# A change to a kernel

A Trainium2 kernel in Tile for eight cores. Each change is traced through the code before it is run; then its result is given, and at the end why.

## The inputs

From the reference program:

~~~python
kernel_name = 'mk_flamingo_gated_d1_seqx_r4_88210a'
~~~

The reference program's inputs, by name, type and shape, before any split over the cores:

~~~text
x: bfloat16 [4, 512, 512]
ctx_1024: bfloat16 [4, 512, 256]
g_xattn: bfloat16 [1]
g_ffn: bfloat16 [1]
L0_xattn_in_proj_w: bfloat16 [512, 256]
L0_xattn_conv_w: bfloat16 [512, 4]
L0_xattn_conv_b: bfloat16 [512]
L0_xattn_x_proj_w: bfloat16 [48, 512]
L0_xattn_dt_proj_w: bfloat16 [512, 16]
L0_xattn_dt_proj_b: bfloat16 [512]
L0_xattn_A_log: bfloat16 [512, 16]
L0_xattn_D: bfloat16 [512]
L0_ffn_gate_w: bfloat16 [8, 512]
L0_ffn_wd: bfloat16 [8, 128, 512]
L0_ffn_bd: bfloat16 [8, 128]
L0_ffn_wu: bfloat16 [8, 512, 128]
L0_ffn_bu: bfloat16 [8, 512]
L0_ffn_ws_d: bfloat16 [128, 512]
L0_ffn_bs_d: bfloat16 [128]
L0_ffn_ws_u: bfloat16 [512, 128]
L0_ffn_bs_u: bfloat16 [512]
~~~

## The kernel

This version passes the check below. Lines that stand in the diff are not repeated here, as marked.

~~~python
import concourse.bass as bass
from concourse import mybir
from concourse.masks import make_identity
from concourse.libnrt import (
    PhysicalAddress,
    get_dma_mask_from_physical,
    logical_to_physical_core_id,
    TRN2_NUM_CORES_PER_NODE as NODE,
)
from concourse.kernels.custom_comms.operand import DstId, remote_transfer
AF = mybir.ActivationFunctionType
ALU = mybir.AluOpType
f32 = mybir.dt.float32
bf = mybir.dt.bfloat16
POOL = mybir.EngineType.Pool
P = 128
L = 512
NS = 16
TC = 256
NCH = L // TC
NB = TC // P
GRP = 4
def input_shard_spec():
    return {
        "x": (("core_a", "core_b"), None, None),
        "ctx_1024": (("core_a", "core_b"), None, None),
        "L0_xattn_dt_proj_w": ("hbm", None),
        "L0_xattn_dt_proj_b": ("hbm",),
        "L0_xattn_A_log": ("hbm", None),
        "L0_xattn_D": ("hbm",),
    }
def _engines(src, dst, want, taken=0):
    free = get_dma_mask_from_physical(src, dst) & ~taken
    es = [e for e in range(16) if free >> e & 1][:want]
    assert len(es) == want
    return sum(1 << e for e in es)
def kernel(tc, ins, outs):
    nc = tc.nc
    out = outs[0]
    x, ctx = ins["x"], ins["ctx_1024"]
    V, S, G, T = nc.vector, nc.scalar, nc.gpsimd, nc.tensor
    groups = [list(range(8))]
    pid = nc.sync.partition_id()
    par = pid % 2
    own = par * 256
    oth = 256 - own
    pidall = pid
    from contextlib import ExitStack
    with ExitStack() as es:
# ... lines 50 to 65 stand in the diff
        make_identity(nc, ident[:])
        xs = []
        for a in range(4):
            xs_ = cst.tile([P, 4 + L], bf, name=f"xs{a}")
            G.memset(xs_[:, 0:4], 0.0)
            xs.append(xs_)
        mhalf = cst.tile([P, 1], f32, name="mhalf")
        G.memset(mhalf[:], -0.5)
        W = ins["L0_xattn_in_proj_w"]
        CW = ins["L0_xattn_conv_w"]
        CB = ins["L0_xattn_conv_b"]
        XP = ins["L0_xattn_x_proj_w"]
        junk = cst.tile([P, 2], f32, name="junk")
        S.activation(out=junk[:], in_=wz[:, 0:2], func=AF.Exp)
        pids = nc.scalar.partition_id()
        pars = pids % 2
        owns = pars * 256
        oths = 256 - owns
        cws, cbs = [], []
        for i, o in enumerate((owns, oths)):
            cw = cst.tile([P, 2, 4], bf, name=f"cw{i}")
            nc.scalar.dma_start(out=cw[:], in_=CW[bass.ds(o, 256), :].rearrange("(a p) k -> p a k", p=P))
            cws.append(cw)
        ctxT = cst.tile([P, 2, L], bf, name="ctxT")
        nc.sync.dma_start_transpose(out=ctxT[:], in_=ctx[0])
        WTs = []
        for i, o in enumerate((own, oth)):
            w_ = cst.tile([P, 2, 256], bf, name=f"WT{i}")
            nc.sync.dma_start_transpose(out=w_[:], in_=W[bass.ds(o, 256), :])
            WTs.append(w_)
        gts = cst.tile([P, 2], bf, name="gts")
        dtw = cst.tile([P, 2, 16], bf, name="dtw")
        nc.gpsimd.dma_start(out=dtw[:], in_=ins["L0_xattn_dt_proj_w"][:].rearrange("(a p) r -> p a r", p=P))
        alog = cst.tile([P, 2, NS], bf, name="alog")
        nc.gpsimd.dma_start(out=alog[:], in_=ins["L0_xattn_A_log"][:].rearrange("(a p) n -> p a n", p=P))
        dtb = cst.tile([P, 2], bf, name="dtb")
        nc.gpsimd.dma_start(out=dtb[:], in_=ins["L0_xattn_dt_proj_b"][:].rearrange("(a p) -> p a", p=P))
        dsk = cst.tile([P, 2], bf, name="dsk")
        nc.gpsimd.dma_start(out=dsk[:], in_=ins["L0_xattn_D"][:].rearrange("(a p) -> p a", p=P))
        for i, o in enumerate((own, oth)):
            cb = cst.tile([P, 2], bf, name=f"cb{i}")
            nc.sync.dma_start(out=cb[:], in_=CB[bass.ds(o, 256)].rearrange("(a p) -> p a", p=P))
            cbs.append(cb)
        xp = cst.tile([48, 2, 256], bf, name="xp")
        for i, o in enumerate((own, oth)):
            nc.sync.dma_start(out=xp[:, i, :], in_=XP[:, bass.ds(o, 256)])
        xz = cst.tile([P, 2, 512], bf, name="xz")
        nc.sync.dma_start(out=gts[:, 0:1], in_=ins["g_xattn"][:].unsqueeze(0).to_broadcast([P, 1]))
# ... lines 114 to 120 stand in the diff
        warmup(10)
        aexp = cst.tile([P, 2, NS], f32, name="aexp")
        S.activation(out=aexp[:], in_=alog[:], func=AF.Exp)
        nA = cst.tile([P, 2, NS], f32, name="nA")
        S.activation(out=junk[:], in_=wz[:, 0:2], func=AF.Silu)
        nc.scalar.dma_start(out=xz[:], in_=x[0, bass.ds(owns, 256), :].rearrange("(a p) l -> p a l", p=P))
        cdg = []
        for a in range(4):
            cd_ = cst.tile([P, 4, P], bf, name=f"cdg{a}")
            eng = V if a < 2 else G
            eng.tensor_tensor(
                out=cd_[:],
                in0=ident[:].unsqueeze(1).to_broadcast([P, 4, P]),
                in1=cws[a // 2][:, a % 2, :].unsqueeze(2).to_broadcast([P, 4, P]),
                op=ALU.mult,
            )
            cdg.append(cd_)
        cbf = cst.tile([P, 4], f32, name="cbf")
        for i in range(2):
            G.tensor_copy(out=cbf[:, 2 * i : 2 * i + 2], in_=cbs[i][:])
        dtbf = cst.tile([P, 2], f32, name="dtbf")
        G.tensor_copy(out=dtbf[:], in_=dtb[:])
        G.tensor_scalar(out=nA[:], in0=aexp[:], scalar1=-1.0, scalar2=None, op0=ALU.mult)
        ddiag = cst.tile([P, 2, P], bf, name="ddiag")
        G.tensor_tensor(
            out=ddiag[:],
            in0=ident[:].unsqueeze(1).to_broadcast([P, 2, P]),
# ... lines 148 to 153 stand in the diff
            pw = ftile([16, 256], bf)
            for a in range(2):
                T.transpose(pw[:, a * P : (a + 1) * P], dtw[:, a, :], ident[:])
            V.tensor_copy(out=dtwT[:], in_=pw[:])
            px = ftile([P, 4, 48], bf)
            for a in range(4):
                T.transpose(px[:, a, :], xp[:, a // 2, (a % 2) * P : (a % 2 + 1) * P], ident[0:48, 0:48])
            V.tensor_copy(out=xpT[:], in_=px[:])
# ... lines 162 to 168 stand in the diff
        def ln_stats(src, tagn):
            st = wk.tile([P, 6], f32, name="st", tag=tagn + "s")
            V.bn_stats(out=st[:], in_=src)
            mv = wk.tile([P, 2], f32, name="mv", tag=tagn + "m")
            V.bn_aggr(out=mv[:], in_=st[:])
            ve = wk.tile([P, 1], f32, name="ve", tag=tagn + "e")
            V.tensor_scalar(out=ve[:], in0=mv[:, 1:2], scalar1=1e-5, scalar2=None, op0=ALU.add)
            rs = wk.tile([P, 1], f32, name="rs", tag=tagn + "r")
            G.tensor_tensor(out=rs[:], in0=ve[:], in1=mhalf[:], op=ALU.pow)
            nb = wk.tile([P, 1], f32, name="nb", tag=tagn + "n")
            V.scalar_tensor_tensor(out=nb[:], in0=mv[:, 0:1], scalar=-1.0, in1=rs[:], op0=ALU.mult, op1=ALU.mult)
            return rs, nb, mv
        u = [cst.tile([P, L], bf, name=f"u{a}") for a in range(4)]
        def in_proj(a):
            pp = ftile([P, L])
            for k in range(2):
# ... lines 185 to 199 stand in the diff
            for a in range(2):
                st = wk.tile([P, 6], f32, name="zs")
                V.bn_stats(out=st[:], in_=xz[:, a, :])
                zst[a] = [st]
            for a in range(2):
                mv = wk.tile([P, 2], f32, name="zm")
                V.bn_aggr(out=mv[:], in_=zst[a][0][:])
                zst[a].append(mv)
            for a in range(2):
                ve = wk.tile([P, 1], f32, name="ze")
                V.tensor_scalar(out=ve[:], in0=zst[a][1][:, 1:2], scalar1=1e-5, scalar2=None, op0=ALU.add)
                rs = wk.tile([P, 1], f32, name="zr")
                G.tensor_tensor(out=rs[:], in0=ve[:], in1=mhalf[:], op=ALU.pow)
                zst[a].append(rs)
        def zstat_b():
            for a in range(2):
                nb = wk.tile([P, 1], f32, name="zn")
                V.scalar_tensor_tensor(out=nb[:], in0=zst[a][1][:, 0:1], scalar=-1.0, in1=zst[a][2][:], op0=ALU.mult, op1=ALU.mult)
                zst[a] = (zst[a][2], nb, None)
        def zsilu(a):
            rs, nb, _ = zst[a]
            S.activation(out=sz[:, a, :], in_=xz[:, a, :], func=AF.Silu, scale=rs[:, 0:1], bias=nb[:, 0:1])
        in_proj(0)
        in_proj(1)
        conv(0)
        in_proj(2)
        wtrans()
        zstat_a()
        conv(1)
        in_proj(3)
        wprod(0)
        wprod(1)
        zstat_b()
        zsilu(0)
        conv(2)
        proj(0)
        zsilu(1)
        conv(3)
        proj(1)
        proj(2)
        proj(3)
        S.activation(out=tg[:], in_=gts[:], func=AF.Tanh)
        for k in range(4):
            T.matmul(pC[:], xpT[:, k, 32:48], u[k][:], start=(k == 0), stop=(k == 3))
        delta = [cst.tile([P, L], f32, name=f"delta{a}") for a in range(2)]
# ... lines 245 to 251 stand in the diff
        nc.sync.dma_start(out=cd[:], in_=cs[:])
        Cb = [[cst.tile([P, GRP, TC], bf, name=f"Cb{c}{g}") for g in range(NS // GRP)] for c in range(NCH)]
        def cload(c, g):
            nc.sync.dma_start(
                out=Cb[c][g][:],
                in_=cd[g * GRP : (g + 1) * GRP, c * TC : (c + 1) * TC].unsqueeze(0).to_broadcast([P, GRP, TC]),
            )
        for g in range(NS // GRP):
            cload(0, g)
        bt = cst.tile([P, L // P, NS, 2], bf, name="bt")
        pB = ftile([P, L // P, NS])
        for tb in range(L // P):
            for k in range(4):
# ... lines 265 to 272 stand in the diff
                op=ALU.mult,
# ... lines 274 to 279 stand in the diff
            for tb in range(L // P):
                T.transpose(pq[:, tb, :], du[a][:, tb * P : (tb + 1) * P], ident[:])
            (V.tensor_copy if a == 0 else S.copy)(out=duT[a][:], in_=pq[:])
        mk_du(0)
        nc.sync.dma_start_transpose(out=wdT[:, :, 0:1024], in_=ins["L0_ffn_wd"][:].rearrange("e b d -> (e b) d"))
        nc.sync.dma_start_transpose(out=wdT[:, :, 1024:1152], in_=ins["L0_ffn_ws_d"][:])
        nc.sync.dma_start_transpose(out=wuT[:, :, 0:4096], in_=ins["L0_ffn_wu"][:].rearrange("e d b -> (e d) b"))
        nc.sync.dma_start_transpose(out=wuT[:, :, 4096:4608], in_=ins["L0_ffn_ws_u"][:])
        for g in range(NS // GRP):
            cload(1, g)
        xr = cst.tile([P, NCH, 512], bf, name="xr")
        nc.sync.dma_start(
            out=xr[:],
# ... lines 293 to 332 stand in the diff
                    tb = c * NB + j
                    T.matmul(
                        py[:, j, a * P : (a + 1) * P],
                        u[a][:, tb * P : (tb + 1) * P],
                        ddiag[:, a, :],
                        start=(a == 0 and j == 0),
# ... lines 339 to 390 stand in the diff
                out=hcs[c, a, g][:, i0 : i0 + n, :],
                in0=hs[c, a, g][:, i0 : i0 + n, :],
                in1=Cb[c][g][:, i0 : i0 + n, :],
                op=ALU.mult,
            )
        def reduce(k, i0=0, n=GRP):
            c, a, g = units[k]
            fin = a == 1 and g == NS // GRP - 1
            for i in range(i0, i0 + n):
                for j in range(NB):
                    T.matmul(
                        pys[c][:, j, a * P : (a + 1) * P],
                        hcs[c, a, g][:, i, j * P : (j + 1) * P],
                        ident[:],
                        start=False,
                        stop=(fin and i == GRP - 1 and j == NB - 1),
                    )
        def gate_y(c):
            yg = wk.tile([P, NB, 256], bf, name="yg")
            V.tensor_tensor(out=yg[:], in0=pys[c][:], in1=szT[:, c * NB : (c + 1) * NB, :], op=ALU.mult)
            return yg
        def exchange(c, yg):
            rx, sem = rxs[c], cc.sems[c]
            if True:
                for arm in tc.SwitchCoreId([POOL], n=4 * NODE):
                    me = arm.logical % 8
                    first = arm.logical - me
                    base = me - me % 2
                    tr, taken = [], 0
                    for j in range(2):
                        ph = logical_to_physical_core_id(first + base + j, arm.node_id_4, trn_type="TRN2")
                        pa = PhysicalAddress.from_phys(ph)
                        m = _engines(arm.pa.phys, ph, 8, taken)
                        taken |= m
                        tr.append(
                            remote_transfer(
                                dst_ids=[DstId(rid=pa.rid, pnc=pa.pnc)],
                                dma_engine_mask=m,
                                remote_sem=sem.sem,
                                src=yg[:, j, :],
                                dst=rx[:, (me % 2) * 256 : (me % 2 + 1) * 256],
                            )
                        )
                    cc.remote_dma_fused(tr)
# ... lines 435 to 450 stand in the diff
                st = wk.tile([P, 6], f32, name="fs")
                V.bn_stats(out=st[:], in_=f.x2[:])
                f.mv = wk.tile([P, 2], f32, name="fm")
                V.bn_aggr(out=f.mv[:], in_=st[:])
                ve = wk.tile([P, 1], f32, name="fe")
# ... lines 456 to 470 stand in the diff
                f.xn = wk.tile([P, 512], bf, name="xn")
                w = 256 if f.tail else 512
                S.activation(out=f.xn[:, 0:w], in_=f.x2[:, 0:w], func=AF.Identity, scale=f.rs[:, 0:1], bias=nb[:, 0:1])
                if f.tail:
                    V.tensor_scalar(out=f.xn[:, 256:512], in0=f.x2[:, 256:512], scalar1=f.rs[:, 0:1], scalar2=nb[:, 0:1], op0=ALU.mult, op1=ALU.add)
            def normT(f):
                pT = ftile([P, 4, P], bf)
                for k in range(4):
                    T.transpose(pT[:, k, :], f.xn[:, k * P : (k + 1) * P], ident[:])
                f.xnT = [wk.tile([P, 2, P], bf, name=f"xnT{q}") for q in range(2)]
                for q in range(2):
                    if f.tail and q == 1:
# ... lines 483 to 499 stand in the diff
                V.tensor_scalar(out=f.tnh[:], in0=f.tnh[:], scalar1=1.0, scalar2=0.5, op0=ALU.add, op1=ALU.mult)
# ... lines 501 to 508 stand in the diff
                if not f.tail:
                    f.bias(g)
                for i, e in enumerate(range(g * 4, min(g * 4 + 4, 9))):
                    for k in range(4):
                        T.matmul(
                            f.ph[g][:, i, :],
                            wdT[:, k, e * P : (e + 1) * P],
                            f.xnT[k // 2][:, k % 2, :],
                            start=False,
                            stop=(k == 3 and e in (3, 7, 8)),
                        )
# ... lines 520 to 528 stand in the diff
                    T.matmul(pbc[:, i, :], sel[:, g * 4 + i, :], f.cT[:], start=True, stop=True)
                if f.tail:
                    f.pbc[g] = pbc
                else:
                    f.pbc[g] = wk.tile([P, 4, P], bf, name=f"cbT{g}")
                    S.copy(out=f.pbc[g][:], in_=pbc[:])
            def scale(f, g):
# ... lines 536 to 553 stand in the diff
            R, sem = Rs[i], cc.sems[NCH + i]
            for arm in tc.SwitchCoreId([POOL], n=4 * NODE):
                me = arm.logical % 8
                first = arm.logical - me
                ph = logical_to_physical_core_id(first, arm.node_id_4, trn_type="TRN2")
                pa = PhysicalAddress.from_phys(ph)
                cc.remote_dma_fused(
                    [
                        remote_transfer(
                            dst_ids=[DstId(rid=pa.rid, pnc=pa.pnc)],
                            dma_engine_mask=_engines(arm.pa.phys, ph, 8),
                            remote_sem=sem.sem,
                            src=fo[:],
                            dst=R[:, me, :],
                        )
                    ]
                )
        def collect(i):
            c, q, w = pieces[i]
            R, sem = Rs[i], cc.sems[NCH + i]
            for arm in tc.SwitchCoreId([POOL], n=4 * NODE):
                if arm.logical % 8 == 0:
                    cc.wait_inc(sem, 64, acquire=[R[:]])
            with tc.If(pid == 0):
                ov = out.rearrange("b (c h t) d -> c h t b d", c=NCH, h=2)
                rv = R[:].rearrange("p (b h) d -> h p b d", h=2)
                for hh in range(2):
                    nc.sync.dma_start(out=ov[c, hh, :, :, q * w : (q + 1) * w], in_=rv[hh])
        pieces = [(0, 0, 512), (1, 0, 256), (1, 1, 256)]
# ... lines 583 to 682 stand in the diff
        f1.spread(1)
        f1.gelu(1)
        f1.scale(0)
        f1.down(2)
        f1.gelu(2)
        f1.scale(1)
        collect(0)
        f1.up_start(2)
        f1.up(0, (0, 1, 2, 3))
        f1.up(1, (0, 1, 2, 3))
        f1.up(0, (8, 4, 5, 6, 7), True)
        f1.result(0)
        gather(1, f1.fo[0])
        f1.up(1, (8, 4, 5, 6, 7), True)
        f1.result(1)
        gather(2, f1.fo[1])
        collect(1)
        collect(2)
~~~

## The check

Each version is built for the chip and then run in the instruction-level simulator with its race detector on. The run must end, and the outputs must be finite and agree with the reference within bounds. A version can fail by a data race, a semaphore race, a deadlock, NaN or inf, wrong values, a read of memory that it has not written, or a refusal by the build. The simulator fills memory that was never written with NaN and refuses most reads of bytes that still belong to an earlier tile. Tile gives a tile its slot at its first write; tiles of one tag take their slots in the order in which the code first writes them, while other ready work may be reordered; a deadlock over slots is found when the kernel is built.

## Change 1, to the kernel above

~~~diff
--- before.py
+++ after.py
@@ -50,16 +50,17 @@
         cst = es.enter_context(tc.sbuf_pool(name="cst", bufs=1))
         wk = es.enter_context(tc.sbuf_pool(name="wk", bufs=2))
         hp = es.enter_context(tc.sbuf_pool(name="hp", bufs=11))
-        atp = es.enter_context(tc.sbuf_pool(name="atp", bufs=20))
         hcp = es.enter_context(tc.sbuf_pool(name="hcp", bufs=6))
-        psB = es.enter_context(tc.psum_pool(name="psB", bufs=3))
+        psB = es.enter_context(tc.psum_pool(name="psB", bufs=2))
         psY = es.enter_context(tc.psum_pool(name="psY", bufs=2))
-        psF = es.enter_context(tc.psum_pool(name="psF", bufs=3))
+        psF = es.enter_context(tc.psum_pool(name="psF", bufs=2))
         es.enter_context(tc.manual_schedule())
         def ftile(shape, dtype=f32):
             return psF.tile(shape, dtype, name="f", tag="f")
         def btile(shape, dtype=f32):
             return psB.tile(shape, dtype, name="pb", tag="pb")
+        def ytile(shape, dtype=f32):
+            return psY.tile(shape, dtype, name="py", tag="py")
         wz = cst.tile([P, 512], bf, name="wz")
         V.memset(wz[:], 0.0)
         ident = cst.tile([P, P], bf, name="ident")
@@ -114,7 +115,7 @@
         nc.sync.dma_start(out=gts[:, 1:2], in_=ins["g_ffn"][:].unsqueeze(0).to_broadcast([P, 1]))
         wdT = cst.tile([P, 4, 1152], bf, name="wdT")
         wuT = cst.tile([P, 1, 4608], bf, name="wuT")
-        warm = psY.tile([P, 512], f32, name="py")
+        warm = ytile([P, 512])
         def warmup(k):
             for _ in range(k):
                 T.matmul(warm[:], wz[:, 0:P], wz[:], start=True, stop=True)
@@ -148,6 +149,13 @@
             in1=dsk[:].unsqueeze(2).to_broadcast([P, 2, P]),
             op=ALU.mult,
         )
+        sel = cst.tile([9, 9, P], bf, name="sel")
+        G.tensor_copy(out=sel[:], in_=ident[0:9, 0:9].unsqueeze(2).to_broadcast([9, 9, P]))
+        onesb = cst.tile([P, P], bf, name="onesb")
+        G.memset(onesb[:], 1.0)
+        atb = [cst.tile([P, GRP, TC], f32, name=f"at{i}") for i in range(4)]
+        for at in atb:
+            G.memset(at[:, :, 0:1], 0.0)
         dtwT = cst.tile([16, 256], bf, name="dtwT")
         xpT = cst.tile([P, 4, 48], bf, name="xpT")
         def wtrans():
@@ -162,7 +170,7 @@
         tg = cst.tile([P, 2], f32, name="tg")
         WdT = cst.tile([P, 4, 256], bf, name="WdT")
         def wprod(i):
-            pv = psY.tile([P, 2, 256], f32, name="py")
+            pv = ftile([P, 2, 256])
             for a in range(2):
                 T.matmul(pv[:, a, :], xp[0:16, i, a * P : (a + 1) * P], dtwT[:], start=True, stop=True)
             (S.copy if i == 0 else V.tensor_copy)(out=WdT[:, 2 * i : 2 * i + 2, :], in_=pv[:])
@@ -185,15 +193,15 @@
                 T.matmul(pp[:], WTs[a // 2][:, k, (a % 2) * P : (a % 2 + 1) * P], ctxT[:, k, :], start=(k == 0), stop=(k == 1))
             V.tensor_copy(out=xs[a][:, 4:], in_=pp[:])
         def conv(a):
-            pc = ftile([P, L])
+            pc = ytile([P, L])
             for k in range(4):
                 T.matmul(pc[:], cdg[a][:, k, :], xs[a][:, 1 + k : 1 + k + L], start=(k == 0), stop=(k == 3))
             S.activation(out=u[a][:], in_=pc[:], func=AF.Silu, bias=cbf[:, a : a + 1])
-        pd = [btile([P, L]) for _ in range(2)]
+        pd = btile([P, 2, L])
         pC = btile([16, L])
         def proj(k):
             for a in range(2):
-                T.matmul(pd[a][:], WdT[:, k, a * P : (a + 1) * P], u[k][:], start=(k == 0), stop=(k == 3))
+                T.matmul(pd[:, a, :], WdT[:, k, a * P : (a + 1) * P], u[k][:], start=(k == 0), stop=(k == 3))
         sz = cst.tile([P, 2, 512], bf, name="sz")
         zst = {}
         def zstat_a():
@@ -245,7 +253,7 @@
         du = [cst.tile([P, L], bf, name=f"du{a}") for a in range(2)]
         duT = [cst.tile([P, L // P, P], bf, name=f"duT{a}") for a in range(2)]
         for a in range(2):
-            S.activation(out=delta[a][:], in_=pd[a][:], func=AF.Softplus, bias=dtbf[:, a : a + 1])
+            S.activation(out=delta[a][:], in_=pd[:, a, :], func=AF.Softplus, bias=dtbf[:, a : a + 1])
         cs = cst.tile([16, L], bf, name="cs")
         V.tensor_copy(out=cs[:], in_=pC[:])
         cd = nc.dram_tensor("cd", [NS, L], bf, kind="Internal")
@@ -265,8 +273,8 @@
                 T.matmul(pB[:, tb, :], u[k][:, tb * P : (tb + 1) * P], xpT[:, k, 16:32], start=(k == 0), stop=(k == 3))
         V.tensor_copy(out=bt[:], in_=pB[:].unsqueeze(3).to_broadcast([P, L // P, NS, 2]))
         dgB = [[cst.tile([P, GRP, P], bf, name=f"dgB{tb}{g}") for g in range(NS // GRP)] for tb in range(L // P)]
-        def mk_dgB(tb, g):
-            V.tensor_tensor(
+        def mk_dgB(tb, g, eng=V):
+            eng.tensor_tensor(
                 out=dgB[tb][g][:].rearrange("p n (q r) -> p n q r", r=2),
                 in0=ident[:].rearrange("p (q r) -> p q r", r=2).unsqueeze(1).to_broadcast([P, GRP, 64, 2]),
                 in1=bt[:, tb, g * GRP : (g + 1) * GRP].unsqueeze(2).to_broadcast([P, GRP, 64, 2]),
@@ -274,6 +282,9 @@
             )
         for j in range(NB):
             mk_dgB(j, 0)
+        for g in (2, 3):
+            for j in range(NB):
+                mk_dgB(j, g, G)
         def mk_du(a):
             V.tensor_tensor(out=du[a][:], in0=delta[a][:], in1=u[a][:], op=ALU.mult)
             pq = ftile([P, L // P, P], bf)
@@ -293,40 +304,46 @@
             in_=x[0].rearrange("(c h t) d -> h t c d", c=NCH, h=2)[bass.ds(par, 1)].squeeze(0),
         )
         gw = cst.tile([8, 512], bf, name="gw")
-        nc.gpsimd.dma_start(out=gw[:], in_=ins["L0_ffn_gate_w"][:])
+        nc.sync.dma_start(out=gw[:], in_=ins["L0_ffn_gate_w"][:])
         bd9 = cst.tile([9, P], bf, name="bd9")
-        nc.gpsimd.dma_start(out=bd9[0:8, :], in_=ins["L0_ffn_bd"][:])
-        nc.gpsimd.dma_start(out=bd9[8:9, :], in_=ins["L0_ffn_bs_d"][:].unsqueeze(0))
+        nc.sync.dma_start(out=bd9[0:8, :], in_=ins["L0_ffn_bd"][:])
+        nc.sync.dma_start(out=bd9[8:9, :], in_=ins["L0_ffn_bs_d"][:].unsqueeze(0))
         bu9 = cst.tile([9, 512], bf, name="bu9")
-        nc.gpsimd.dma_start(out=bu9[0:8, :], in_=ins["L0_ffn_bu"][:])
-        nc.gpsimd.dma_start(out=bu9[8:9, :], in_=ins["L0_ffn_bs_u"][:].unsqueeze(0))
-        identf = cst.tile([P, P], f32, name="identf")
-        G.tensor_copy(out=identf[:], in_=ident[:])
-        onesf = cst.tile([P, P], f32, name="onesf")
-        G.memset(onesf[:], 1.0)
-        sel = cst.tile([9, 9, P], bf, name="sel")
-        G.tensor_copy(out=sel[:], in_=ident[0:9, 0:9].unsqueeze(2).to_broadcast([9, 9, P]))
+        nc.sync.dma_start(out=bu9[0:8, :], in_=ins["L0_ffn_bu"][:])
+        nc.sync.dma_start(out=bu9[8:9, :], in_=ins["L0_ffn_bs_u"][:].unsqueeze(0))
         szT = cst.tile([P, 4, 256], bf, name="szT")
-        gwT = cst.tile([P, 4, 8], f32, name="gwT")
+        gwT = cst.tile([P, 4, 8], bf, name="gwT")
         S8 = cst.tile([P, 8], f32, name="S8")
-        def late_setup():
-            for tb in range(4):
-                pz = ftile([P, 256], bf)
-                for a in range(2):
-                    T.transpose(pz[:, a * P : (a + 1) * P], sz[:, a, tb * P : (tb + 1) * P], ident[:])
-                S.activation(out=szT[:, tb, :], in_=pz[:], func=AF.Copy, scale=tg[:, 0:1])
+        xrT = [cst.tile([P, 4, P], bf, name=f"xrT{c}") for c in range(NCH)]
+        a0 = cst.tile([P, 2, NS], f32, name="a0")
+        prod = cst.tile([P, 2, NS], bf, name="prod")
+        def mk_szT(tb):
+            pz = ftile([P, 256], bf)
+            for a in range(2):
+                T.transpose(pz[:, a * P : (a + 1) * P], sz[:, a, tb * P : (tb + 1) * P], ident[:])
+            S.activation(out=szT[:, tb, :], in_=pz[:], func=AF.Copy, scale=tg[:, 0:1])
+        def mk_a0():
+            for a in range(2):
+                V.tensor_scalar(out=a0[:, a, :], in0=nA[:, a, :], scalar1=delta[a][:, TC : TC + 1], scalar2=None, op0=ALU.mult)
+            S.activation(out=a0[:], in_=a0[:], func=AF.Exp)
+        def mk_xrT(c):
+            px_ = ftile([P, 4, P], bf)
+            for k in range(4):
+                T.transpose(px_[:, k, :], xr[:, c, k * P : (k + 1) * P], ident[:])
+            S.copy(out=xrT[c][:], in_=px_[:])
+        def mk_gate():
             pg = ftile([P, 4, 8], bf)
             for k in range(4):
                 T.transpose(pg[:, k, :], gw[:, k * P : (k + 1) * P], ident[0:8, 0:8])
             S.copy(out=gwT[:], in_=pg[:])
             ps8 = ftile([P, 8])
             for k in range(4):
-                T.matmul(ps8[:], onesf[:], gwT[:, k, :], start=(k == 0), stop=(k == 3))
+                T.matmul(ps8[:], onesb[:], gwT[:, k, :], start=(k == 0), stop=(k == 3))
             S.copy(out=S8[:], in_=ps8[:])
         hprev = [[None] * (NS // GRP) for _ in range(2)]
         pys = {}
         def ssm_start(c):
-            py = psY.tile([P, NB, 256], f32, name="py")
+            py = ytile([P, NB, 256])
             pys[c] = py
             for a in range(2):
                 for j in range(NB):
@@ -339,52 +356,66 @@
                         stop=False,
                     )
         units = [(c, a, g) for c in range(NCH) for a in range(2) for g in range(NS // GRP)]
-        NPAIR = 2 * len(units)
+        NU = len(units)
         pbs, hs, hcs = {}, {}, {}
         def bmm(k):
-            if k >= NPAIR:
+            if k >= NU:
                 return
-            c, a, g = units[k // 2]
-            n0 = 2 * (k % 2)
-            pb = btile([P, 2, TC])
-            for j in range(NB):
-                tb = c * NB + j
-                T.matmul(
-                    pb[:, :, j * P : (j + 1) * P],
-                    duT[a][:, tb, :],
-                    dgB[tb][g][:, n0 : n0 + 2, :],
-                    start=True,
-                    stop=True,
+            c, a, g = units[k]
+            pb = btile([P, GRP, TC])
+            for q in range(GRP // 2):
+                n0 = 2 * q
+                for j in reversed(range(NB)):
+                    tb = c * NB + j
+                    carry = c > 0 and j == 0
+                    T.matmul(
+                        pb[:, n0 : n0 + 2, j * P : (j + 1) * P],
+                        duT[a][:, tb, :],
+                        dgB[tb][g][:, n0 : n0 + 2, :],
+                        start=True,
+                        stop=not carry,
+                    )
+                    if carry:
+                        T.matmul(
+                            pb[:, n0 : n0 + 2, 0:1],
+                            ident[:],
+                            prod[:, a, g * GRP + n0 : g * GRP + n0 + 2].unsqueeze(2),
+                            start=False,
+                            stop=True,
+                        )
+            pbs[k] = pb
+        def exps(k):
+            if k >= NU:
+                return
+            c, a, g = units[k]
+            for i in range(GRP):
+                n = g * GRP + i
+                S.activation(
+                    out=atb[k % 4][:, i, 1:],
+                    in_=delta[a][:, c * TC + 1 : (c + 1) * TC],
+                    func=AF.Exp,
+                    scale=nA[:, a, n : n + 1],
                 )
-            pbs[k] = pb
-        ats = {}
-        def exps(k):
-            if k >= NPAIR:
-                return
-            c, a, g = units[k // 2]
-            for i in range(2):
-                n = g * GRP + 2 * (k % 2) + i
-                at = atp.tile([P, TC], f32, name="at")
-                S.activation(
-                    out=at[:], in_=delta[a][:, c * TC : (c + 1) * TC], func=AF.Exp, scale=nA[:, a, n : n + 1]
-                )
-                ats[k, i] = at
         def scans(k):
-            c, a, g = units[k // 2]
-            if k % 2 == 0:
-                hs[c, a, g] = hp.tile([P, GRP, TC], bf, name="h")
-                hcs[c, a, g] = hcp.tile([P, GRP, TC], bf, name="hc")
-            h = hs[c, a, g]
-            for i in range(2):
-                m = 2 * (k % 2) + i
-                V.tensor_tensor_scan(
-                    out=h[:, m, :],
-                    data0=ats[k, i][:],
-                    data1=pbs[k][:, i, :],
-                    initial=0.0 if c == 0 else hs[0, a, g][:, m, TC - 1 : TC],
-                    op0=ALU.mult,
-                    op1=ALU.add,
-                )
+            c, a, g = units[k]
+            h = hs[c, a, g] = hp.tile([P, GRP, TC], bf, name="h")
+            hcs[c, a, g] = hcp.tile([P, GRP, TC], bf, name="hc")
+            V.tensor_tensor_scan(
+                out=h[:].rearrange("p n t -> p (n t)"),
+                data0=atb[k % 4][:].rearrange("p n t -> p (n t)"),
+                data1=pbs[k][:].rearrange("p n t -> p (n t)"),
+                initial=0.0,
+                op0=ALU.mult,
+                op1=ALU.add,
+            )
+        def carry_out(k):
+            c, a, g = units[k]
+            G.tensor_tensor(
+                out=prod[:, a, g * GRP : (g + 1) * GRP],
+                in0=a0[:, a, g * GRP : (g + 1) * GRP],
+                in1=hs[c, a, g][:, :, TC - 1],
+                op=ALU.mult,
+            )
         def cmul(eng, k, i0, n):
             c, a, g = units[k]
             eng.tensor_tensor(
@@ -435,16 +466,22 @@
                 cc.wait_inc(sem, 16, acquire=[rx[:]])
             return rx
         class FFN:
-            def __init__(f, c, alloc, tail):
-                f.c, f.alloc, f.tail = c, alloc, tail
+            def __init__(f, c, tail):
+                f.c, f.tail = c, tail
                 f.ph = {}
                 f.ge = {}
                 f.pbc = {}
                 f.hT = [wk.tile([P, 4 if g < 2 else 1, P], bf, name=f"hT{g}") for g in range(3)]
             def bias(f, g):
                 n = 4 if g < 2 else 1
-                f.ph[g] = f.alloc([P, n, P])
-                T.matmul(f.ph[g][:], bd9[:], sel[:, g * 4 : g * 4 + n, :], start=True, stop=False)
+                if f.tail:
+                    if g == 0:
+                        f.pA = btile([P, 8, P])
+                        f.pB = btile([P, 2, 512])
+                    f.ph[g] = f.pA[:, 4 * g : 4 * g + 4, :] if g < 2 else f.pB[:, 0:1, 0:P]
+                else:
+                    f.ph[g] = ytile([P, n, P])[:]
+                T.matmul(f.ph[g], bd9[:], sel[:, g * 4 : g * 4 + n, :], start=True, stop=False)
             def x2_stat(f, rx):
                 f.x2 = wk.tile([P, 512], f32, name="x2")
                 V.tensor_tensor(out=f.x2[:], in0=xr[:, f.c, :], in1=rx[:], op=ALU.add)
@@ -456,15 +493,17 @@
                 V.tensor_scalar(out=ve[:], in0=f.mv[:, 1:2], scalar1=1e-5, scalar2=None, op0=ALU.add)
                 f.rs = wk.tile([P, 1], f32, name="fr")
                 G.tensor_tensor(out=f.rs[:], in0=ve[:], in1=mhalf[:], op=ALU.pow)
-            def logits(f):
-                pf = ftile([P, 4, P])
+            def logits(f, rx):
+                pr = ftile([P, 4, P], bf)
                 for k in range(4):
-                    T.transpose(pf[:, k, :], f.x2[:, k * P : (k + 1) * P], identf[:])
-                x2T = wk.tile([P, 4, P], f32, name="x2T")
-                S.copy(out=x2T[:], in_=pf[:])
+                    T.transpose(pr[:, k, :], rx[:, k * P : (k + 1) * P], ident[:])
+                rxT = wk.tile([P, 4, P], bf, name="rxT")
+                S.copy(out=rxT[:], in_=pr[:])
                 f.plg = ftile([P, 8])
                 for k in range(4):
-                    T.matmul(f.plg[:], x2T[:, k, :], gwT[:, k, :], start=(k == 0), stop=(k == 3))
+                    T.matmul(f.plg[:], xrT[f.c][:, k, :], gwT[:, k, :], start=(k == 0), stop=False)
+                for k in range(4):
+                    T.matmul(f.plg[:], rxT[:, k, :], gwT[:, k, :], start=False, stop=(k == 3))
             def norm(f):
                 nb = wk.tile([P, 1], f32, name="fn")
                 V.scalar_tensor_tensor(out=nb[:], in0=f.mv[:, 0:1], scalar=-1.0, in1=f.rs[:], op0=ALU.mult, op1=ALU.mult)
@@ -483,17 +522,18 @@
                         V.tensor_copy(out=f.xnT[q][:], in_=pT[:, 2 * q : 2 * q + 2, :])
                     else:
                         S.copy(out=f.xnT[q][:], in_=pT[:, 2 * q : 2 * q + 2, :])
-            def gate1(f):
+            def gate1a(f):
                 nm = wk.tile([P, 1], f32, name="nm")
                 V.tensor_scalar(out=nm[:], in0=f.mv[:, 0:1], scalar1=-1.0, scalar2=None, op0=ALU.mult)
                 f.lg = wk.tile([P, 8], f32, name="lg")
                 V.scalar_tensor_tensor(out=f.lg[:], in0=S8[:], scalar=nm[:, 0:1], in1=f.plg[:], op0=ALU.mult, op1=ALU.add)
                 f.m8 = wk.tile([P, 8], f32, name="m8")
                 V.max(out=f.m8[:], in_=f.lg[:])
-                hb = wk.tile([P, 1], f32, name="hb")
-                V.tensor_scalar(out=hb[:], in0=f.m8[:, 0:1], scalar1=f.m8[:, 1:2], scalar2=-0.5, op0=ALU.add, op1=ALU.mult)
+                f.hb = wk.tile([P, 1], f32, name="hb")
+                V.tensor_scalar(out=f.hb[:], in0=f.m8[:, 0:1], scalar1=f.m8[:, 1:2], scalar2=-0.5, op0=ALU.add, op1=ALU.mult)
+            def gate1b(f):
                 lc = wk.tile([P, 8], f32, name="lc")
-                V.tensor_scalar(out=lc[:], in0=f.lg[:], scalar1=hb[:, 0:1], scalar2=f.rs[:, 0:1], op0=ALU.add, op1=ALU.mult)
+                V.tensor_scalar(out=lc[:], in0=f.lg[:], scalar1=f.hb[:, 0:1], scalar2=f.rs[:, 0:1], op0=ALU.add, op1=ALU.mult)
                 f.tnh = wk.tile([P, 8], f32, name="tnh")
                 S.activation(out=f.tnh[:], in_=lc[:], func=AF.Tanh)
             def gate2(f):
@@ -501,8 +541,10 @@
                 cmb = wk.tile([P, 9], bf, name="cmb")
                 V.memset(cmb[:, 8:9], 1.0)
                 V.scalar_tensor_tensor(out=cmb[:, 0:8], in0=f.lg[:], scalar=f.m8[:, 1:2], in1=f.tnh[:], op0=ALU.is_ge, op1=ALU.mult)
+                f.cmb = cmb
+            def gate3(f):
                 pcT = ftile([9, P], bf)
-                T.transpose(pcT[:], cmb[:], ident[:])
+                T.transpose(pcT[:], f.cmb[:], ident[:])
                 f.cT = wk.tile([9, P], bf, name="cT")
                 (V.tensor_copy if f.tail else S.copy)(out=f.cT[:], in_=pcT[:])
             def down(f, g):
@@ -520,9 +562,9 @@
             def gelu(f, g):
                 if g < 2:
                     f.ge[g] = wk.tile([P, 4, P], bf, name=f"ge{g}")
-                    S.activation(out=f.ge[g][:], in_=f.ph[g][:], func=AF.Gelu)
+                    S.activation(out=f.ge[g][:], in_=f.ph[g], func=AF.Gelu)
                 else:
-                    S.activation(out=f.hT[2][:], in_=f.ph[2][:], func=AF.Gelu)
+                    S.activation(out=f.hT[2][:], in_=f.ph[2], func=AF.Gelu)
             def spread(f, g):
                 pbc = ftile([P, 4, P])
                 for i in range(4):
@@ -536,18 +578,18 @@
                 V.tensor_tensor(out=f.hT[g][:], in0=f.ge[g][:], in1=f.pbc[g][:], op=ALU.mult)
             def up_start(f, nh):
                 f.nh, f.w = nh, 512 // nh
-                f.po = [(f.alloc if f.tail else ftile)([P, f.w]) for _ in range(nh)]
+                f.po = [f.pB[:, 1, 0:256], ytile([P, 256])[:]] if f.tail else [ftile([P, 512])[:]]
                 for q in range(nh):
-                    T.matmul(f.po[q][:], f.cT[:], bu9[:, q * f.w : (q + 1) * f.w], start=True, stop=False)
+                    T.matmul(f.po[q], f.cT[:], bu9[:, q * f.w : (q + 1) * f.w], start=True, stop=False)
             def up(f, q, es_, last=False):
                 for e in es_:
                     o = e * 512 + q * f.w
-                    T.matmul(f.po[q][:], f.hT[e // 4][:, e % 4, :], wuT[:, 0, o : o + f.w], start=False, stop=(last and e == es_[-1]))
+                    T.matmul(f.po[q], f.hT[e // 4][:, e % 4, :], wuT[:, 0, o : o + f.w], start=False, stop=(last and e == es_[-1]))
             def result(f, q):
                 if q == 0:
                     f.fo = [wk.tile([P, f.w], bf, name=f"fo{f.c}{i}") for i in range(f.nh)]
                 V.scalar_tensor_tensor(
-                    out=f.fo[q][:], in0=f.po[q][:], scalar=tg[:, 1:2], in1=f.x2[:, q * f.w : (q + 1) * f.w], op0=ALU.mult, op1=ALU.add
+                    out=f.fo[q][:], in0=f.po[q], scalar=tg[:, 1:2], in1=f.x2[:, q * f.w : (q + 1) * f.w], op0=ALU.mult, op1=ALU.add
                 )
         def gather(i, fo):
             c, q, w = pieces[i]
@@ -583,100 +625,104 @@
         rxs = [cst.tile([P, 512], bf, name=f"rx{c}") for c in range(NCH)]
         Rs = [cst.tile([P, 8, w], bf, name=f"R{i}") for i, (c, q, w) in enumerate(pieces)]
         NG = NS // GRP
-        HALF = NPAIR // 2
-        EA = 6
-        LAG = 4
+        HALF = NU // 2
+        EA = 2
         for k in range(EA):
             exps(k)
         ssm_start(0)
+        bmm(0)
         for j in range(NB):
             mk_dgB(j, 1)
-        bmm(0)
-        bmm(1)
-        res0 = []
-        f0 = None
-        for k in range(NPAIR):
-            exps(k + EA)
-            bmm(k + 2)
-            scans(k)
-            u_ = k // 2
-            if k == 1:
-                mk_du(1)
-            if k == 8:
-                late_setup()
-            if k == 13:
-                cc = es.enter_context(
-                    tc.collective(replica_groups=groups, shared_outs=[t[:] for t in rxs + Rs], sems=NCH + len(pieces))
-                )
-            if k in (1, 3):
-                for j in range(NB):
-                    mk_dgB(j, u_ + 2)
-            elif k in (9, 11, 13, 15):
-                for j in range(NB):
-                    mk_dgB(NB + j, u_ - 4)
-            if k % 2 == 1 and k < NPAIR - 1:
-                cmul(G, u_, 0, GRP)
-            r = k - LAG
-            if r >= 0 and r % 2 == 1:
-                reduce(r // 2)
+        f0 = FFN(0, False)
+        f1 = FFN(1, True)
+        for k in range(NU):
+            c, a, g = units[k]
             if k == HALF:
                 ssm_start(1)
-                f0 = FFN(0, ftile, False)
-            if k == HALF + 4:
+            exps(k + EA)
+            bmm(k + 1)
+            scans(k)
+            if k == 0:
+                mk_du(1)
+            if k < NU - 1:
+                cmul(G, k, 0, GRP)
+            if c == 0:
+                carry_out(k)
+            if k >= 2:
+                reduce(k - 2)
+            if 0 <= k + 2 - HALF < NG:
+                for j in range(NB):
+                    mk_dgB(NB + j, k + 2 - HALF)
+            if 2 <= k < 6:
+                mk_szT(k - 2)
+            if k == 1:
+                mk_a0()
+            if k == 6:
+                cc = es.enter_context(
+                    tc.collective(
+                        replica_groups=groups, shared_outs=[t[:] for t in rxs + Rs], sems=NCH + len(pieces)
+                    )
+                )
+            if k == 7:
+                mk_gate()
+                mk_xrT(0)
+            if k == 8:
+                mk_xrT(1)
+            if k == HALF + 1:
                 yg = gate_y(0)
                 rx = exchange(0, yg)
-            if k == HALF + 6:
+            if k == HALF + 2:
                 f0.x2_stat(rx)
-                f0.logits()
-            if k == HALF + 8:
+                f0.logits(rx)
+            if k == HALF + 3:
                 f0.norm()
-                f0.gate1()
+                f0.gate1a()
+                f0.gate1b()
                 f0.normT()
-            if k == HALF + 9:
+            if k == HALF + 4:
                 f0.gate2()
+                f0.gate3()
                 f0.down(0)
-            if k == HALF + 10:
+            if k == HALF + 5:
                 f0.gelu(0)
                 f0.spread(0)
                 f0.down(1)
-            if k == HALF + 11:
+                f0.spread(1)
+                f0.gelu(1)
+                f0.down(2)
+            if k == HALF + 6:
                 f0.scale(0)
-                f0.gelu(1)
-                f0.spread(1)
-                f0.down(2)
-            if k == HALF + 12:
                 f0.scale(1)
                 f0.gelu(2)
-            if k == HALF + 13:
                 f0.up_start(1)
                 f0.up(0, (8, 0, 1, 2, 3, 4, 5, 6, 7), True)
-            if k == HALF + 14:
-                f0.result(0)
-        for r in range(NPAIR - LAG, NPAIR):
-            if r % 2 == 1 and r < NPAIR - 1:
-                reduce(r // 2)
-        for i in range(GRP):
-            cmul(V, len(units) - 1, i, 1)
-            reduce(len(units) - 1, i, 1)
-        yg = gate_y(1)
-        f1 = FFN(1, btile, True)
-        for g in range(3):
-            f1.bias(g)
-        warm2 = psY.tile([P, 512], f32, name="py")
+        warm2 = None
         def keep_warm(k):
             for _ in range(k):
                 T.matmul(warm2[:], wz[:, 0:P], wz[:], start=True, stop=True)
-        keep_warm(6)
+        warm2 = ytile([P, 512])
+        reduce(NU - 2)
+        keep_warm(5)
+        for i in range(GRP):
+            cmul(V, NU - 1, i, 1)
+            reduce(NU - 1, i, 1)
+        yg = gate_y(1)
+        f0.result(0)
+        for g in range(3):
+            f1.bias(g)
+        keep_warm(5)
         rx = exchange(1, yg)
         gather(0, f0.fo[0])
+        f1.logits(rx)
         f1.x2_stat(rx)
-        f1.logits()
-        keep_warm(3)
+        keep_warm(7)
+        f1.gate1a()
         f1.norm()
-        f1.gate1()
+        f1.gate1b()
         f1.normT()
+        f1.gate2()
         f1.down(0)
-        f1.gate2()
+        f1.gate3()
         f1.gelu(0)
         f1.down(1)
         f1.spread(0)
~~~

### Trace

1. Hunks in order.
 - Pools: `atp` dropped, psB 3→2, psF 3→2, `ytile` added on tag `py`.
 - `warm` moves to `ytile`.
 - `sel`, `onesb` and four `atb` tiles come early, with a GpSimd memset of column 0.
 - `wprod` moves to psF and `conv` to psY.
 - `pd` becomes one [P,2,L] tile.
 - Softplus reads `pd[:, a, :]`.
 - `mk_dgB` takes an engine; groups 2 and 3 go to GpSimd.
 - The `gw`, `bd9`, `bu9` loads move to sync; `gwT` is bf16; `xrT`, `a0`, `prod`, `mk_szT`, `mk_a0`, `mk_xrT`, `mk_gate` are new.
 - `bmm`, `exps` and `scans` work per unit of four states; `carry_out` is new.
 - FFN: PSUM tiles, `logits(rx)`, gate split, `up_start`.
 - The main loop runs 16 units with new call positions, and the tail is reordered.

2. PSUM budget. Tag `pb` has maximum size [P,2,512] f32 or [P,4,256] f32, both 4096 bytes, two banks; two slots take four banks. `py` takes 2×2048 and `f` takes 2×2048. The sum is 4+2+2 = 8 banks, exactly the size of PSUM. No matmul output crosses a bank: `pb[:, n0 : n0 + 2, j * P : (j + 1) * P]` stays in bank q, and `pd[:, a, :]` is one bank each. The budget closes.

3. Slots of `pb` early on: `pd` takes one and `pC` the other. `bmm(0)` needs one of the two released, `pd` by the Softplus activations or `pC` by the copy into `cs`, all written earlier. `bmm(1)` needs the other released, also earlier. After that `bmm(k+1)` waits for `scans(k-1)`. No cycle.

4. Does the second `start=True` in a bank damage `bmm`? For c=1, q=0: j=1 first writes columns 128..255 of two states. Then j=0 with `start=True` clears the bank's bits, but not its data, and writes columns 0..127, setting their bits. The carry matmul with `start=False` names column 0, whose bit was just set, so it adds. The Trainium skill's PSUM page says a first matmul clears bits over the whole 2 KiB bank and leaves data alone; the carry matmul right behind the j=0 matmul is what makes this order right.

5. The merged scan. Column 0 of each state in `atb` is zero, so the state restarts there with data1. `exps` writes columns 1..255 only, `delta[a][:, c * TC + 1 : (c + 1) * TC]`, 255 elements on each side. `exps(k+2)` reuses the tile of unit k-2, whose scan is already written. For k=0: tile 2 is fresh. For k=15: `exps(17)` returns. The memset zeros persist. This part holds, provided the carry in `prod` is right for c=1.

6. Who writes `prod` before `bmm(8)`? `bmm(8)` is called at k=7 and reads `prod[:, 0, 0:4]`, whose writer is `carry_out(0)` at k=0. `bmm(15)` at k=14 reads what `carry_out(7)` wrote at k=7. Each part is written in time as far as `prod` goes.

7. Who writes `a0` before `carry_out`? The tile is declared by `a0 = cst.tile([P, 2, NS], f32, name="a0")` and nothing writes it there. The only writers are inside `mk_a0`: `V.tensor_scalar(out=a0[:, a, :], ...)` and then `S.activation(out=a0[:], in_=a0[:], func=AF.Exp)`. The only call is `if k == 1: mk_a0()`.
 Trip k=0: `exps(2)`, `bmm(1)`, `scans(0)`, `mk_du(1)`, `cmul(G, 0, 0, GRP)`, then, as c is 0, `carry_out(0)`, which reads `in0=a0[:, a, g * GRP : (g + 1) * GRP]` = `a0[:, 0, 0:4]`. No write of `a0` has been traced.
 Trip k=1: `carry_out(1)` stands above `if k == 1`, so it reads `a0[:, 0, 4:8]`, also ahead of `mk_a0`.
 Trip k=2 onward reads after both writers.

8. Could reordering put `mk_a0` ahead? Tile takes dependencies from the traced order of accesses: a read traced before a write makes the write wait for the read, not the reverse. Delaying the read until after the write is therefore excluded. All added lines are in the diff, so no unprinted line can call `mk_a0` or write the new name `a0`. The tile also has no slot when `carry_out(0)` reads it, because a slot comes with the first write. So the read is of memory never written, on every schedule. If the bytes were read as the fill, NaN would go into `prod` and by `bmm(8)` into the scans of chunk 1, but the read itself comes first.

9. Remaining places. `mk_dgB(NB + j, k + 2 - HALF)` runs at k=6..9 for groups 0..3, each one trip ahead of `bmm(8..11)` at k=7..10; closed. `duT[1]` is made at k=0 and first used by `bmm(4)` at k=3; closed. `szT` is made at k=2..5 and used by `gate_y(0)` at k=9; closed. `xrT` and `gwT` come at k=7 and 8, before `logits` at k=10.

10. Tag `py` late: `py1` holds one slot until `gate_y(1)`; `ph[0]`, `ph[1]`, `ph[2]` take turns in the other, with `gelu(0)` before `down(1)` and `gelu(1)` before `down(2)`. `warm2` follows `gelu(2)`. `f1.po[1]` can take the slot of `py1`, freed by `gate_y(1)`, which precedes it. No cycle.

11. `f1`: `pA` spans two banks, one per bias group; `pB` bank 0 holds `ph[2]` and bank 1 `po[0]`, so their starting matmuls do not clear each other's bits. GpSimd's new operands (among them `atb`, `dgB`, `prod`, `a0`, `hs`) all lie in SBUF, which is legal for an engine barred from PSUM.

12. Weighing: the banks, slots, scan restart and accumulation order close on printed lines. One fault stands and is certain on every schedule: `carry_out(0)` and `carry_out(1)` read `a0` before its first write in `mk_a0`. It should be met as a read of unwritten memory; NaN is the outcome only if the read were let through.

Verdict before the run: it reads memory that it has not written, or goes out of bounds (chance of passing: 3 in 100).

### Result

The version read memory that it had not written, or went out of bounds.

~~~text
concourse.bass_interp.WorkerFailure: Worker process crashed during simulation: 1 (exit code 1), 2 (exit code 1), 3 (exit code 1), 4 (exit code 1), 5 (exit code 1), 6 (exit code 1), 7 (exit code 1), 8 (exit code 1)
Worker 1 raised RuntimeError: Attempt to read data for sbuf tensor a0_413 (id: 105) accessed memory that's uninitialized
(The other workers' errors are in this exception's `raised`, and on stderr.)
~~~

## Trying a fix

Step 7 found it: `a0_413` in the message is the tile `a0`, read by `carry_out(0)` and `carry_out(1)` before `mk_a0` runs. `mk_a0` needs only `nA` and `delta`, both ready before the loop, so it must be called at k=0 above `carry_out`.

~~~diff
--- before.py
+++ after.py
@@ -645,4 +645,5 @@
             if k == 0:
                 mk_du(1)
+                mk_a0()
             if k < NU - 1:
                 cmul(G, k, 0, GRP)
@@ -656,6 +657,4 @@
             if 2 <= k < 6:
                 mk_szT(k - 2)
-            if k == 1:
-                mk_a0()
             if k == 6:
                 cc = es.enter_context(
~~~

Both halves of `a0` and the Exp over them now precede every `carry_out`, so each read waits for a write. No tile, slot or PSUM bank is added, and no dependency points back into the scans. The remaining risk is a fault that the crash hid: the bank bits around the carry matmul, or rounding of `prod` in bf16. Those counts close in the trace. Chance of passing: 88 in 100.

The patched version passed the check.

The run confirms that calling `mk_a0()` before the first `carry_out` cures the fault, in the simulator; the patched version was not run on a chip. Every part of the change stays, and V and S only compute `a0` one trip earlier. The try's "must be called at k=0 above `carry_out`" is too narrow: a call before the loop would also serve, since `nA` and `delta` are ready there. Its "Those counts close in the trace" is too broad: the trace does not follow the rounding of `prod` in bf16. For that only the pass speaks, in the simulator and within the check's bounds.

## Why change 1 failed

Tile takes dependencies from the traced order of accesses, so a tile's first write has to be traced before its first read. Before the change there was no `a0`: chunk 1 took its carry through `initial=0.0 if c == 0 else hs[0, a, g][:, m, TC - 1 : TC]`, from a scan already written.

The version was not run on a chip; if the chip makes no such check, GpSimd would multiply by whatever bytes stand there. The products go to `prod[:, 0, 0:8]`, which `bmm(8)` and `bmm(9)` add into chunk 1's carries, so the results would likely be harmed.

The trace in hindsight. The trace's forecast was right. Steps 7 and 8 decided it, and both hold: the order of the calls, and the exclusion of a reordering that would save them. The failing run stopped at that read and so, in the simulator, tested nothing behind it. The patched version differs only in the place of the `mk_a0` call, so its pass settles for the simulator the doubts weighed in steps 4 to 6, 9 and 11, such as the carry accumulation and the bank bits of `pB`.

To carry over. When a change adds a precomputed tile and a loop that consumes it, run the first trips by hand and check that the call which fills the tile stands above the first reader in program order, since Tile will not move a read behind a later write.
